# A change to a kernel

A Trainium2 kernel in raw Bass. Each change is traced through the code before it is run; then its result is given, and at the end why.

## The inputs

From the reference program:

~~~python
kernel_name = 'mk_gnn_preln_d4_gnn_r32_6e41b1'
~~~

The reference program's inputs, by name, type and shape:

~~~text
x: float32 [3125, 64]
src: int32 [103125]
dst: int32 [103125]
edge_attr_64: float32 [103125, 64]
edge_weight: float32 [103125]
edge_weight_n2: float32 [103125]
L0_gnn_W: float32 [64, 64]
L0_gnn_b: float32 [64]
L0_gnn_eps: float32 []
L1_gnn_W: float32 [64, 64]
L1_gnn_b: float32 [64]
L2_gnn_W: float32 [64, 64]
L2_gnn_b: float32 [64]
L2_gnn_deg_coeff: float32 [2]
L2_gnn_coeff_param: float32 [3]
L2_gnn_scale_param: float32 [1]
L3_gnn_W1: float32 [64, 128]
L3_gnn_b1: float32 [128]
L3_gnn_W2: float32 [128, 64]
L3_gnn_b2: float32 [64]
L3_gnn_bn_gamma: float32 [64]
L3_gnn_bn_beta: float32 [64]
~~~

## The kernel

This version passes the check below. Parts that the changes do not touch are left out, as marked.

~~~python
import numpy as np
import concourse.bass as bass
from concourse import mybir
from contextlib import ExitStack
N = 3125
E = 103125
D = 64
P = 128
HID = 128
NB = -(-N // P)
NP_ = NB * P
GROUP = 8 * P
NG = -(-E // GROUP)
NT = -(-E // P)
TPP = 7
WIN = 8
A = 8
BW = -(-N // A)
NPAIR = -(-N // (WIN * 4 * 2))
NWIN = NPAIR * 8
ROWS = A * BW
NOWHERE = 8191
BATCH = 3
NTP = NT + BATCH
LN_EPS = 1e-5
BN_EPS = 1e-5
COS_EPS = 1e-8
RING = 5
MOST = 2048
def gnn(nc, x_in, src_g, dst_g, src_t, dst_t, dst_n, ew_t, ew2_t, edge_attr,
        w0T, b0, eps0, w1T, b1, w2, b2, deg_coeff, coeff_param, scale_param,
        w3a, b3a, w3b, b3b, bn_gamma, bn_beta, out):
    f32, bf16, f16, i32 = mybir.dt.float32, mybir.dt.bfloat16, mybir.dt.float16, mybir.dt.int32
    ALU, ACT, AX = mybir.AluOpType, mybir.ActivationFunctionType, mybir.AxisListType
    ds = bass.ds
    ctx = ExitStack()
    with ctx:
        def sb(name, shape, dt=f32):
            return ctx.enter_context(nc.sbuf_tensor(name, shape, dt))
        def pb(name, shape):
            return ctx.enter_context(nc.psum_tensor(name, shape, f32))
        def sem(name):
            return ctx.enter_context(nc.semaphore(name))
        table = [nc.dram_tensor(f"node_table{n}", [NP_, D], f32) for n in range(3)]
        base_T = nc.dram_tensor("base_T", [NP_, ROWS], f32)
        count = nc.dram_tensor("count", [NP_, NP_], f16)
        tile_lo_d = nc.dram_tensor("tile_lo_d", [TPP * P], f32)
        tile_hi_d = nc.dram_tensor("tile_hi_d", [TPP * P], f32)
        ranges_d = nc.dram_tensor("ranges_d", [NG, 10], i32)
        deg_d = nc.dram_tensor("deg_d", [NP_], f32)
        inv_norm_d = nc.dram_tensor("inv_norm_d", [NP_], f32)
# ... lines 52 to 58 left out
        ident = sb("ident", [P, P])
# ... lines 60 to 64 left out
        group_lo = sb("group_lo", [NG, 8])
        group_hi = sb("group_hi", [NG, 8])
        group_ends = sb("group_ends", [NG, 2])
        window_row = sb("window_row", [P, 2])
        ends_f = sb("ends_f", [NG, 10])
        ends_i = sb("ends_i", [NG, 10], i32)
        x = sb("x", [P, NB, D])
        h = sb("h", [P, NB, D])
        xc = sb("xc", [P, NB, D])
        hT = sb("hT", [D, NP_])
        acc = sb("acc", [P, NB + 1, P])
        stat = sb("stat", [P, 4, NB])
        rdeg = sb("rdeg", [P, NB])
        deg_rows = sb("deg_rows", [NB, P])
        inv_row = sb("inv_row", [NB, P])
        idx = sb("idx", [P, 2, 8], i32)
        gathered = sb("gathered", [P, 2, 8 * D])
        ea = sb("ea", [P, 2, 8 * D])
        msg_ea = sb("msg_ea", [P, 2, 8, 2 * D])
        onehot = sb("onehot", [P, 2, GROUP])
# ... lines 85 to 90 left out
        deg_out = sb("deg_out", [NWIN // 4, 4, WIN])
        w0 = sb("w0", [D, D])
        w1 = sb("w1", [P, D])
        w2s = sb("w2s", [D, D])
        w3 = sb("w3", [P, HID])
        w3ea = sb("w3ea", [P, HID])
        many = sb("many", [NB, P])
        many_blocks = sb("many_blocks", [NB, 1])
        gather_i = sb("gather_i", [1, 1], i32)
        w3o = sb("w3o", [HID, D])
        b_bc = sb("b_bc", [P, 3, D])
        b3a_c = sb("b3a_c", [HID, 1])
        col64 = sb("col64", [D, 8])
        coef = sb("coef", [P, 24])
        zero_bf = sb("zero_bf", [P, P], bf16)
        zeros = sb("zeros", [P, BW + 1])
        arena = sb("arena", [P, max(NP_ + 4 * RING * BW, NTP * 4 * A // 2)])
        def prep(n, dt=f32):
            v = arena[:, n * TPP * P:(n + 1) * TPP * P]
            return v if dt == f32 else v.bitcast(dt)
        edge_values = arena[:, 0:NTP * 4 * A // 2].bitcast(bf16).rearrange("p (t c a) -> p t c a", c=4, a=A)
        acc_flat = acc[:, :, :].rearrange("p b n -> p (b n)")
        x_flat, h_flat, xc_flat = (t[:, :, :].rearrange("p b d -> p (b d)") for t in (x, h, xc))
        inv_bc = arena[:, 0:NP_]
        rings = arena[:, NP_:NP_ + 4 * RING * BW].rearrange("p (r s w) -> p r s w", r=4, s=RING)
        base_in, clamp_t, pos_t, neg_t = (rings[:, r] for r in range(4))
        count_tiles = arena[:, 0:RING * NP_ // 2].bitcast(f16).rearrange("p (s n) -> p s n", s=RING)
        sums = arena[:, RING * NP_ // 2:RING * NP_ // 2 + NP_]
        h_parts = arena[:, RING * NP_ // 2 + NP_:RING * NP_ // 2 + 3 * NP_ // 2].bitcast(f16).rearrange("p (b c) -> p b c", b=NB)
        stage_count = stage[:, :, :].bitcast(f16)[0:D, :, 0:BW]
        hidden = onehot[:, 0, :].rearrange("p (s n) -> p s n", s=2)
        win_ps = pb("win_ps", [P, 2, 512])
        agg_ps = pb("agg_ps", [P, 2, 512])
        misc = pb("misc", [P, 4, 512])
        misc_flat = misc[:, :, :].rearrange("p a b -> p (a b)")
        cos_ps = [win_ps[:, 0, 0:BW], win_ps[:, 1, 0:BW], agg_ps[:, 0, 0:BW], agg_ps[:, 1, 0:BW], misc[:, 3, 0:BW]]
        prop_ps = misc[0:D, 2, 0:BW]
        sum_ps = [win_ps[:, 0, :], win_ps[:, 1, :], agg_ps[:, 0, :], agg_ps[:, 1, :], misc[:, 0, :], misc[:, 1, :],
                  misc[:, 2, 0:NP_ - 6 * 512]]
        names = ("dst_nat_in edges_in tiles_in coef_in weights_in nodes_in bounds_st bounds_ld ranges_st ranges_ld "
                 "iota_made bounds_ok ranges_ok ident_ok rhs_ones zero_ok prep_sp_z prep_sp "
                 "tables_ok var_ready std_ready h_ready table_st tr_ready tr_taken z_ready mm_ready "
                 "idx_ready msg_added msg_ready oh_ready agg_done agg_taken pass_done "
                 "in_window_ok visit_ready visit_done win_done staged deg_parts_ok "
                 "deg_mm deg_copied deg_st deg_ld rdeg_ok "
                 "wh_ready norm2_ready norm_ready inv_ready inv_tr inv_copied inv_st inv_ld "
                 "cos_ready pn_ready sub_done clamp_ready tb_ready gain_ready prop_done prop_taken "
                 "prop_tr hid_ready hid_act out_ready out_act bn_var bn_std bn_done bn_tr "
                 "x_ready out_st dve_seq act_seq count_pad many_ok many_mm gather_ok acc_cleared "
                 "parts_seq parts_ready count_used sum_done sums_ready").split()
        s = {n: sem(n) for n in names}
        gather_in = [sem(f"gather_in{i}") for i in range(2)]
        group_done = [sem(f"group_done{i}") for i in range(2)]
        ea_in = [sem(f"ea_in{i}") for i in range(2)]
        stage_st = [sem(f"stage_st{i}") for i in range(4)]
        count_ld = [sem(f"count_ld{i}") for i in range(RING)]
        base_ld = [sem(f"base_ld{i}") for i in range(RING)]
        block = ctx.enter_context(nc.Block())
        HALF = [NG - NG // 2, NG // 2]
        TR_GROUPS = -(-NB // 4)
        def bc(ap, axis, n):
            shape = list(ap.shape)
            shape.insert(axis, n)
            return ap.unsqueeze(axis).to_broadcast(shape)
        def masked(eng, value, mask):
            low = nc.s_assert_within(value & mask, 0, mask, skip_runtime_bounds_check_because="it is masked")
            return eng.snap(low)
        def load_ranges(eng, regs, it):
            eng.reg_load(regs, ranges[0:1, ds(it * 10, 10)])
            most = (NB - 1, NB) + 4 * (NT - 1, NT)
            return [eng.snap(r, min_val=0, max_val=m) for r, m in zip(regs, most)]
        def load_choice(eng):
            eng.wait_ge(s["gather_ok"], 1)
            return eng.value_load(gather_i[0:1, 0:1], min_val=0, max_val=NB * P * P)
        @block.sync
        def _(sp):
            sp.dma_start(prep(0, i32), dst_n).then_inc(s["dst_nat_in"], 16)
            sp.dma_start(x[:, 0:NB - 1, :], x_in[0:(NB - 1) * P, :].rearrange("(b p) d -> p b d", p=P)).then_inc(s["nodes_in"], 16)
            sp.wait_ge(s["zero_ok"], 1)
            sp.dma_start(x[0:N - (NB - 1) * P, NB - 1, :], x_in[(NB - 1) * P:N, :]).then_inc(s["nodes_in"], 16)
            for n, (a, dt) in enumerate(((dst_t, i32), (src_t, i32), (dst_g, i32), (ew_t, f32), (ew2_t, f32))):
                sp.dma_start(prep(1 + n, dt)[:, 0:a.shape[1]], a).then_inc(s["tiles_in"], 16)
            sp.dma_start(src_group[:, :], src_g).then_inc(s["edges_in"], 16)
            for n, a in enumerate((deg_coeff, coeff_param, scale_param, eps0)):
                at = (0, 2, 5, 6)[n]
                sp.dma_start(coef[:, at:at + a.shape[1]], a.partition_broadcast(P)).then_inc(s["coef_in"], 16)
            sp.wait_ge(s["bounds_ok"], 1)
            for d, t in ((tile_lo_d, tile_lo), (tile_hi_d, tile_hi)):
                sp.dma_start(d[:].rearrange("(p t) -> p t", t=TPP), t[:, :]).then_inc(s["bounds_st"], 16)
            sp.wait_ge(s["bounds_st"], 32)
            for d, n, g in ((tile_lo_d, 6, group_lo), (tile_hi_d, 7, group_hi)):
                sp.dma_start(prep(n), d[:].rearrange("(o t) -> o t", o=1).partition_broadcast(P)).then_inc(s["bounds_ld"], 16)
                sp.dma_start(g[:, :], d[0:NG * 8].rearrange("(g t) -> g t", t=8)).then_inc(s["bounds_ld"], 16)
            sp.wait_ge(s["ranges_ok"], 1)
# ... lines 185 to 188 left out
            for k in range(4):
                sp.dma_start(base_T[NWIN * WIN + k * rows:NWIN * WIN + (k + 1) * rows, :].rearrange("r (a b) -> (r a) b", a=A),
                             zeros[0:rows * A, 0:BW]).then_inc(stage_st[k], 16)
                sp.dma_start(count[NWIN * WIN + k * rows:NWIN * WIN + (k + 1) * rows, 0:ROWS].rearrange("r (a b) -> r a b", a=A),
                             zeros[0:rows * A, :].bitcast(f16)[:, 0:BW]).then_inc(stage_st[k], 16)
# ... lines 194 to 203 left out
            def store_table(n):
                sp.wait_ge(s["h_ready"], n + 1)
                sp.dma_start(table[(0, 1, None, 2)[n]][:, :].rearrange("(b p) d -> p b d", p=P), h[:, :, :]).then_inc(s["table_st"], 16)
            store_table(0)
            def load_ea(it, first_edge, half):
                sp.wait_ge(s["msg_ready"], it + 1)
                sp.dma_start(ea[:, half, :],
                             edge_attr[ds(first_edge, GROUP), :].rearrange("(p t) d -> p (t d)", p=P)).then_inc(ea_in[half], 16)
            def store_windows(it):
                for k in range(4):
                    sp.wait_ge(s["staged"], it * 4 + k + 3)
                    sp.dma_start(base_T[ds(it * 32 + k * WIN, WIN), :].rearrange("d (a b) -> a d b", a=A),
                                 stage[D:P, k, :]).then_inc(stage_st[k], 16)
                    sp.dma_start(count[ds(it * 32 + k * WIN, WIN), 0:ROWS].rearrange("d (a b) -> a d b", a=A),
                                 stage_count[:, k, :]).then_inc(stage_st[k], 16)
# ... lines 219 to 232 left out
            def source_sums(layer, n):
                with sp.If(gather > 0):
                    store_table(n)
                with sp.Else():
                    with sp.Fori(0, NB // RING) as i:
                        for k in range(RING):
                            sp.wait_ge(s["count_used"], i * RING + layer * NB + k + 1)
                            sp.dma_start_transpose(count_tiles[:, k, :], count[:, ds(i * (RING * P) + k * P, P)]).then_inc(count_ld[k], 16)
                    sp.sem_inc(s["table_st"], 16)
            for k in range(4):
                sp.wait_ge(stage_st[k], 32 * (2 * NPAIR + 1))
            sp.wait_ge(s["count_pad"], 16)
            source_sums(0, 1)
            sp.wait_ge(s["inv_copied"], 1)
            sp.dma_start(inv_norm_d[:].rearrange("(b p) -> b p", p=P), inv_row[:, :]).then_inc(s["inv_st"], 16)
            sp.wait_ge(s["inv_st"], 16)
            sp.dma_start(inv_bc, inv_norm_d[:].rearrange("(o n) -> o n", o=1).partition_broadcast(P)).then_inc(s["inv_ld"], 16)
            with sp.Fori(0, A) as a:
                for k in range(NB):
                    sp.wait_ge(s["gain_ready"], a * NB + k + 1)
                    sp.dma_start(base_in[:, k % RING, :], base_T[k * P:(k + 1) * P, ds(a * BW, BW)]).then_inc(base_ld[k % RING], 16)
            sp.wait_ge(s["prop_done"], A * NB + RING)
            source_sums(1, 3)
            sp.wait_ge(s["x_ready"], 1)
            sp.dma_start(out[0:(NB - 1) * P, :].rearrange("(b p) d -> p b d", p=P), x[:, 0:NB - 1, :]).then_inc(s["out_st"], 16)
            sp.dma_start(out[(NB - 1) * P:N, :], x[0:N - (NB - 1) * P, NB - 1, :]).then_inc(s["out_st"], 16)
            sp.wait_ge(s["out_st"], 32)
        @block.gpsimd
        def _(gp):
            acc_i = acc_flat.bitcast(i32)
            nc.gpsimd.iota(row_of_i[:, :], [[0, 1]], base=0, channel_multiplier=1).then_inc(s["iota_made"], 1)
            nc.gpsimd.iota(acc_i[:, 0:NP_], [[1, NP_]], base=0, channel_multiplier=0).then_inc(s["iota_made"], 1)
            gp.sem_inc(s["tb_ready"], RING)
            gp.wait_ge(s["edges_in"], 16)
            groups = gp.alloc_register("gp_groups")
            gp.reg_mov(groups, 0)
            def gather_group(p, it, half, use):
                if p == 0:
                    gp.wait_ge(s["msg_added"], it + 1)
                else:
                    gp.wait_ge(group_done[half], HALF[half] * p + 1 + use)
                nc.gpsimd.tensor_copy(idx[:, half, :], src_group[:, ds(it * 8, 8)]).then_inc(s["idx_ready"], 1)
                gp.wait_ge(s["idx_ready"], p * NG + it + 1 if isinstance(it, int) else gp.snap(groups, min_val=0) + 1)
                gp.reg_add(groups, groups, 1)
                for j in range(8):
                    nc.gpsimd.indirect_dma_start(
                        gathered[:, half, j * D:(j + 1) * D], None, table[p][:, :],
                        bass.IndirectOffsetOnAxis(ap=idx[:, half, j:j + 1], axis=0)).then_inc(gather_in[half], 16)
            def gather_pass(p):
                gp.wait_ge(s["table_st"], 16 * (p + 1))
                with gp.Fori(0, NG // 2) as i:
                    gather_group(p, i * 2, 0, i)
                    gather_group(p, i * 2 + 1, 1, i)
                gather_group(p, NG - 1, 0, NG // 2)
            gather_pass(0)
            gather = load_choice(gp)
            with gp.If(gather > 0):
                gather_pass(1)
            with gp.Fori(0, A) as a:
                for k in range(NB):
                    gp.wait_ge(base_ld[k % RING], (a * (NB // RING) + k // RING + 1) * 16)
                    gp.wait_ge(s["clamp_ready"], a * NB + k + 1)
                    nc.gpsimd.tensor_tensor(base_in[:, k % RING, :], base_in[:, k % RING, :],
                                            clamp_t[:, k % RING, :], ALU.mult).then_inc(s["tb_ready"], 1)
            with gp.If(gather > 0):
                gather_pass(2)
        @block.scalar
        def _(act):
            done = [0]
            def link(ins):
                done[0] += 1
                ins.then_inc(s["act_seq"], 1)
                act.wait_ge(s["act_seq"], done[0])
            act.sem_inc(s["staged"], 2)
            act.sem_inc(s["msg_ready"], 2)
            def std(n):
                act.wait_ge(s["var_ready"], n + 1)
                nc.scalar.activation(stat[:, 2, :], stat[:, 1, :], ACT.Sqrt).then_inc(s["std_ready"], 1)
            std(0)
            act.wait_ge(s["prep_sp_z"], 1)
            for v in (prep(5)[:, 0:NT], coef[:, 7:8]):
                link(nc.scalar.activation(v, v, ACT.Abs))
                link(nc.scalar.activation(v, v, ACT.Exp, scale=-1.0))
                link(nc.scalar.activation(v, v, ACT.Ln, bias=1.0))
            nc.scalar.activation(coef[:, 2:5], coef[:, 2:5], ACT.Exp).then_inc(s["prep_sp"], 1)
            def take_transposed(n):
                for q in range(TR_GROUPS):
                    w = min(4, NB - 4 * q) * P
                    act.wait_ge(s["tr_ready"], n * TR_GROUPS + q + 1)
                    nc.scalar.copy(hT[:, q * 512:q * 512 + w], misc[0:D, q % 3, 0:w]).then_inc(s["tr_taken"], 1)
            take_transposed(0)
            def relu_group(it, half, use):
                act.wait_ge(ea_in[half], use * 16 + 16)
                act.wait_ge(s["msg_added"], it + 3)
                nc.scalar.copy(msg_ea[:, half, :, D:2 * D], ea[:, half, :].rearrange("p (t d) -> p t d", d=D))
                nc.scalar.activation(msg_ea[:, half, :, 0:D], msg_ea[:, half, :, 0:D], ACT.Relu).then_inc(s["msg_ready"], 1)
            def take_windows(it, first, end):
                for k in range(first, end):
                    act.wait_ge(s["win_done"], it * 4 + k + 1)
                    nc.scalar.copy(deg_parts[:, ds(it * 4 + k, 1)], win_ps[0:D, k % 2, BW:BW + 1])
                    act.wait_ge(stage_st[k], it * 32 + 32)
                    nc.scalar.copy(stage_count[:, k, :], win_ps[0:D, k % 2, 0:BW])
                    nc.scalar.copy(stage[D:P, k, :], win_ps[D:P, k % 2, 0:BW]).then_inc(s["staged"], 1)
# ... lines 336 to 343 left out
            for it in range(2 * NPAIR + 1, NG):
                relu_group(it, it % 2, it // 2)
            act.wait_ge(s["deg_mm"], 1)
            nc.scalar.copy(deg_out[:, :, :].rearrange("w j d -> w (j d)"), win_ps[0:NWIN // 4, 0, 0:4 * WIN]).then_inc(s["deg_copied"], 1)
            gather = load_choice(act)
            def take_sums(layer):
                with act.If(gather > 0):
                    pass
                with act.Else():
                    for j in range(0, 7, 2):
                        act.wait_ge(s["sum_done"], layer * 7 + j + 1)
                        w = sum_ps[j].shape[-1]
                        nc.scalar.copy(sums[:, j * 512:j * 512 + w], sum_ps[j]).then_inc(s["sums_ready"], 1)
            std(1)
            take_transposed(1)
            take_sums(0)
            std(2)
            take_transposed(2)
            act.wait_ge(s["norm2_ready"], 1)
            nc.scalar.activation(stat[:, 1, :], stat[:, 0, :], ACT.Sqrt).then_inc(s["norm_ready"], 1)
            take_transposed(3)
            act.wait_ge(s["inv_tr"], 1)
            nc.scalar.copy(inv_row[:, :], misc[0:NB, 3, 0:P]).then_inc(s["inv_copied"], 1)
            with act.Fori(0, A) as a:
                for k in range(NB):
                    n = a * NB + k
                    act.wait_ge(s["cos_ready"], n + 1)
                    act.wait_ge(s["prop_done"], n + 1)
                    nc.scalar.activation(pos_t[:, k % RING, :], cos_ps[k % RING], ACT.Relu, scale=coef[:, 12:13])
                    nc.scalar.activation(neg_t[:, k % RING, :], cos_ps[k % RING], ACT.Relu, scale=coef[:, 13:14]).then_inc(s["pn_ready"], 1)
                act.wait_ge(s["prop_done"], a * NB + NB + RING)
                nc.scalar.copy(acc_flat[0:D, ds(a * BW, BW)], prop_ps).then_inc(s["prop_taken"], 1)
            std(3)
            take_sums(1)
            for q in range(TR_GROUPS):
                w = min(4, NB - 4 * q) * P
                act.wait_ge(s["hid_ready"], q + 1)
                if q >= 2:
                    act.wait_ge(s["out_ready"], q - 1)
                nc.scalar.activation(hidden[:, q % 2, 0:w], misc[:, q % 2, 0:w], ACT.Relu, bias=b3a_c[:, :]).then_inc(s["hid_act"], 1)
                act.wait_ge(s["out_ready"], q + 1)
                nc.scalar.activation(hT[:, q * 512:q * 512 + w], misc[0:D, 2 + q % 2, 0:w], ACT.Identity, bias=col64[:, 0:1]).then_inc(s["out_act"], 1)
            act.wait_ge(s["bn_var"], 1)
            nc.scalar.activation(col64[:, 5:6], col64[:, 4:5], ACT.Sqrt).then_inc(s["bn_std"], 1)
        @block.vector
        def _(dve):
            done = [0]
            def link(ins):
                done[0] += 1
                ins.then_inc(s["dve_seq"], 1)
                dve.wait_ge(s["dve_seq"], done[0])
# ... lines 395 to 413 left out
            def layernorm_relu(n):
                link(v.tensor_reduce(stat[:, 0, :], x[:, :, :], AX.X, ALU.add))
                link(v.tensor_scalar(stat[:, 0, :], stat[:, 0, :], 1.0 / D, None, ALU.mult))
                link(v.tensor_tensor(xc[:, :, :], x[:, :, :], bc(stat[:, 0, :], 2, D), ALU.subtract))
                link(v.tensor_tensor(h_flat, xc_flat, xc_flat, ALU.mult))
                link(v.tensor_reduce(stat[:, 1, :], h[:, :, :], AX.X, ALU.add))
                v.tensor_scalar(stat[:, 1, :], stat[:, 1, :], 1.0 / D, LN_EPS, ALU.mult, ALU.add).then_inc(s["var_ready"], 1)
                dve.wait_ge(s["std_ready"], n + 1)
                link(v.reciprocal(stat[:, 3, :], stat[:, 2, :]))
                v.scalar_tensor_tensor(h[:, :, :], xc[:, :, :], 0.0, bc(stat[:, 3, :], 2, D), ALU.max, ALU.mult).then_inc(s["h_ready"], 1)
                dve.wait_ge(s["h_ready"], n + 1)
# ... lines 425 to 441 left out
            v.tensor_scalar(coef[:, 9:10], coef[:, 5:6], 0.0, None, ALU.max)
            v.tensor_copy(coef[:, 7:8], coef[:, 5:6]).then_inc(s["prep_sp_z"], 1)
            link(v.tensor_scalar(chunk, src_f, float(BW), None, ALU.is_ge))
            for a in range(2, A):
# ... lines 446 to 451 left out
                link(v.tensor_copy(base_parts[:, :, c], z))
                if c < 2:
                    link(v.tensor_tensor(z, z, base_parts[:, :, c], ALU.subtract))
            link(v.tensor_tensor(coef[:, 7:8], coef[:, 7:8], coef[:, 9:10], ALU.add))
            link(v.tensor_reduce(coef[:, 8:9], coef[:, 2:5], AX.X, ALU.add))
            link(v.reciprocal(coef[:, 8:9], coef[:, 8:9]))
            link(v.tensor_tensor(coef[:, 7:8], coef[:, 7:8], coef[:, 8:9], ALU.mult))
            link(v.tensor_scalar(coef[:, 12:15], coef[:, 2:5], coef[:, 7:8], None, ALU.mult))
            v.tensor_scalar(coef[:, 15:16], coef[:, 6:7], 1.0, None, ALU.add)
            link(v.tensor_scalar(coef[:, 13:14], coef[:, 13:14], -1.0, None, ALU.mult))
            dve.wait_ge(s["bounds_ld"], 64)
            lo_bc, hi_bc, hit, cand = prep(6)[0:NG, 0:NT], prep(7)[0:NG, 0:NT], prep(8)[0:NG, 0:NT], prep(9)[0:NG, 0:NT]
            v.tensor_reduce(group_ends[:, 0:1], group_lo[:, :], AX.X, ALU.min)
            link(v.tensor_reduce(group_ends[:, 1:2], group_hi[:, :], AX.X, ALU.max))
            link(v.tensor_copy(ends_i[:, 0:2], group_ends[:, :]))
            link(v.tensor_scalar(ends_i[:, 0:2], ends_i[:, 0:2], 7, None, ALU.arith_shift_right))
            link(v.tensor_copy(ends_f[:, 0:2], ends_i[:, 0:2]))
            v.tensor_scalar(ends_f[:, 0:1], ends_f[:, 0:1], float(NB - 1), None, ALU.min)
            v.tensor_scalar(ends_f[:, 1:2], ends_f[:, 1:2], 1.0, float(NB), ALU.add, ALU.min)
# ... lines 471 to 493 left out
            dve.sem_inc(s["gain_ready"], RING)
# ... lines 495 to 504 left out
            def take_agg(n, rows, signal):
                sums = acc[0:rows, ds(dve.snap(prev, min_val=0, max_val=NB), 1), :]
                buf = masked(dve, (n + 1), 1)
                dve.wait_ge(s["agg_done"], n + 1)
                dve.wait_ge(s["agg_taken"], n + 1)
                v.tensor_tensor(sums, sums, agg_ps[0:rows, ds(buf, 1), 0:P], ALU.add).then_inc(signal, 1)
            def onehots(it, first, end, rows):
                with dve.Fori(first, end) as b:
                    n = dve.snap(aggs, min_val=0)
                    buf = masked(dve, n, 1)
                    v.tensor_tensor(onehot[:, ds(buf, 1), :].rearrange("p o (t n) -> p (o t) n", t=8),
                                    bc(iota_node[:, ds(b * P, P)], 1, 8),
                                    bc(dst_group[:, ds(it * 8, 8)], 2, P), ALU.is_equal).then_inc(s["oh_ready"], 1)
                    take_agg(n, rows, s["agg_taken"])
                    dve.reg_mov(prev, b)
                    dve.reg_add(aggs, aggs, 1)
# ... lines 521 to 534 left out
            def add_group(it, half, use):
                dve.wait_ge(group_done[half], use + 1)
                dve.wait_ge(gather_in[half], use * P + P)
                dve.wait_ge(ea_in[half], use * 16 + 16)
                v.tensor_tensor(msg_ea[:, half, :, 0:D], gathered[:, half, :].rearrange("p (t d) -> p t d", d=D),
                                ea[:, half, :].rearrange("p (t d) -> p t d", d=D), ALU.add).then_inc(s["msg_added"], 1)
            def group(p, it, half, use, windows):
                r = load_ranges(dve, regs, it)
                onehots(it, r[0], r[1], P if p == 0 else D)
                for k in range(4 if windows else 0):
                    window_visits(it, k, r[2 + 2 * k], r[3 + 2 * k])
                    if k == 0:
                        add_group(it + 1, 1 - half, use + half)
                if p == 0 and not windows and it + 1 < NG:
                    add_group(it + 1, 1 - half, use + half)
# ... lines 550 to 581 left out
            def source_sums(layer):
                with dve.If(gather > 0):
                    v.memset(acc_flat[0:D, :], 0.0).then_inc(s["acc_cleared"], 1)
                    dve.wait_ge(s["acc_cleared"], layer + 1)
                    edge_pass(layer + 1)
                    v.memset(sums[D:P, :], 0.0)
                    v.tensor_copy(sums[0:D, :], acc_flat[0:D, 0:NP_]).then_inc(s["sums_ready"], 7)
                with dve.Else():
                    v.tensor_copy(h_parts[:, :, 0:D], h[:, :, :]).then_inc(s["parts_seq"], 1)
                    dve.wait_ge(s["parts_seq"], 2 * layer + 1)
                    v.tensor_tensor(xc[:, :, :], h[:, :, :], h_parts[:, :, 0:D], ALU.subtract).then_inc(s["parts_seq"], 1)
                    dve.wait_ge(s["parts_seq"], 2 * layer + 2)
                    v.tensor_scalar(h_parts[:, :, D:P], xc[:, :, :], float(MOST), None, ALU.mult).then_inc(s["parts_ready"], 1)
                    for j in range(1, 7, 2):
                        dve.wait_ge(s["sum_done"], layer * 7 + j + 1)
                        v.tensor_copy(sums[:, j * 512:(j + 1) * 512], sum_ps[j]).then_inc(s["sums_ready"], 1)
# ... lines 598 to 603 left out
            layernorm_relu(2)
            dve.wait_ge(s["mm_ready"], 3)
            v.tensor_tensor(h[:, :, :], node_ps, bc(b_bc[:, 2, :], 1, NB), ALU.add).then_inc(s["wh_ready"], 1)
            dve.wait_ge(s["wh_ready"], 1)
            link(v.tensor_tensor(xc_flat, h_flat, h_flat, ALU.mult))
            v.tensor_reduce(stat[:, 0, :], xc[:, :, :], AX.X, ALU.add).then_inc(s["norm2_ready"], 1)
            dve.wait_ge(s["norm_ready"], 1)
            link(v.tensor_scalar(stat[:, 1, :], stat[:, 1, :], 1e-30, None, ALU.max))
            v.reciprocal(stat[:, 2, :], stat[:, 1, :]).then_inc(s["inv_ready"], 1)
            dve.wait_ge(s["inv_ld"], 16)
            def clamp(a, k):
                dve.wait_ge(s["tb_ready"], a * NB + k + 1)
                v.tensor_scalar(clamp_t[:, k % RING, :], inv_bc[:, ds(a * BW, BW)], stat[:, 2, k:k + 1], 1.0 / COS_EPS,
                                ALU.mult, ALU.min).then_inc(s["clamp_ready"], 1)
            def combine(a, k):
                dve.wait_ge(s["pn_ready"], a * NB + k + 1)
                pos = pos_t[:, k % RING, :]
                v.tensor_tensor(pos, pos, neg_t[:, k % RING, :], ALU.subtract).then_inc(s["sub_done"], 1)
                dve.wait_ge(s["tb_ready"], a * NB + k + 1 + RING)
                dve.wait_ge(s["sub_done"], a * NB + k + 1)
                v.tensor_tensor(pos, pos, base_in[:, k % RING, :], ALU.mult).then_inc(s["gain_ready"], 1)
            with dve.Fori(0, A) as a:
                for step in range(NB + 2):
                    if step < NB:
                        clamp(a, step)
                    if step >= 2:
                        combine(a, step - 2)
            link(v.scalar_tensor_tensor(x_flat, h_flat, coef[:, 14:15], x_flat, ALU.mult, ALU.add))
            dve.wait_ge(s["prop_tr"], 1)
            link(v.tensor_tensor(x[:, :, :], x[:, :, :], node_ps, ALU.add))
            layernorm_relu(3)
            source_sums(1)
            dve.wait_ge(s["out_act"], TR_GROUPS)
            nodes, cen, sq = hT[:, 0:N], acc_flat[0:D, 0:N], arena[0:D, 0:N]
            link(v.tensor_reduce(col64[:, 3:4], nodes, AX.X, ALU.add))
            link(v.tensor_scalar(col64[:, 3:4], col64[:, 3:4], 1.0 / N, None, ALU.mult))
# ... lines 640 to 650 left out
        def _(pe):
# ... lines 652 to 656 left out
            pe.sem_inc(s["prop_done"], RING)
# ... lines 658 to 661 left out
            def transpose_nodes(n):
                for q in range(TR_GROUPS):
                    if n * TR_GROUPS + q >= 3:
                        pe.wait_ge(s["tr_taken"], n * TR_GROUPS + max(q - 2, 0))
                    for b in range(4 * q, min(4 * q + 4, NB)):
                        last = nc.tensor.transpose(misc[0:D, q % 3, (b % 4) * P:(b % 4 + 1) * P], h[:, b, :], ident[:, :])
                    last.then_inc(s["tr_ready"], 1)
            def node_product(w):
                for b in range(NB):
                    last = mm(misc_flat[:, b * D:(b + 1) * D], lhsT=hT[:, b * P:(b + 1) * P], rhs=w[:, :], start=True, stop=True)
                last.then_inc(s["mm_ready"], 1)
# ... lines 673 to 715 left out
            def edge_pass(p):
                n_pairs = NPAIR if p == 0 else NG // 2
                with pe.Fori(0, n_pairs) as i:
                    group(p, i * 2, 0, i, p == 0)
                    group(p, i * 2 + 1, 1, i, p == 0)
                for it in range(2 * n_pairs, NG):
                    group(p, it, it % 2, it // 2, False)
# ... lines 723 to 738 left out
            def source_sums(layer):
                with pe.If(gather > 0):
                    edge_pass(layer + 1)
                with pe.Else():
                    pe.wait_ge(s["parts_ready"], layer + 1)
                    pe.wait_ge(s["tr_taken"], (2, 4)[layer] * TR_GROUPS)
                    for j in range(7):
                        w = sum_ps[j].shape[-1]
                        mm(sum_ps[j], lhsT=zero_bf[:, :], rhs=zeros[:, 0:w // 2].bitcast(bf16), start=True, stop=False)
                    with pe.Fori(0, NB // RING) as i:
                        for k in range(RING):
                            pe.wait_ge(count_ld[k], i * 16 + 16 * (NB // RING * layer + 1))
                            for j in range(7):
                                w = sum_ps[j].shape[-1]
                                last = mm(sum_ps[j], lhsT=h_parts[:, ds(i * RING + k, 1), :].rearrange("p o m -> p (o m)"),
                                          rhs=count_tiles[:, k, j * 512:j * 512 + w], start=False, stop=False)
                            last.then_inc(s["count_used"], 1)
                    for j in range(7):
                        mm(sum_ps[j][:, 0:1], lhsT=zero_bf[:, :], rhs=zero_bf[:, 0:1], start=False, stop=True).then_inc(s["sum_done"], 1)
                pe.wait_ge(s["sums_ready"], 7 * layer + 7)
            source_sums(0)
            pe.wait_ge(s["tr_taken"], 2 * TR_GROUPS)
            for b in range(NB):
                mm(misc_flat[:, b * D:(b + 1) * D], lhsT=hT[:, b * P:(b + 1) * P], rhs=w1[0:D, :], start=True, stop=False)
                last = mm(misc_flat[:, b * D:(b + 1) * D], lhsT=sums[:, b * P:(b + 1) * P], rhs=w1[:, :], start=False, stop=True)
            last.then_inc(s["mm_ready"], 1)
            pe.wait_ge(s["h_ready"], 3)
            transpose_nodes(2)
            pe.wait_ge(s["tr_taken"], 3 * TR_GROUPS)
            node_product(w2s)
            pe.wait_ge(s["wh_ready"], 1)
            transpose_nodes(3)
            pe.wait_ge(s["inv_ready"], 1)
            pe.wait_ge(s["tr_taken"], 4 * TR_GROUPS)
            nc.tensor.transpose(misc[0:NB, 3, 0:P], stat[:, 2, :], ident[:, :]).then_inc(s["inv_tr"], 1)
            pe.wait_ge(s["inv_copied"], 1)
            def propagate(a, k):
                if k == 0:
                    pe.wait_ge(s["prop_taken"], a + 1)
                pe.wait_ge(s["gain_ready"], a * NB + k + 1 + RING)
                mm(prop_ps, lhsT=h[:, k, :], rhs=pos_t[:, k % RING, :], start=k == 0, stop=k == NB - 1).then_inc(s["prop_done"], 1)
            pe.sem_inc(s["prop_taken"], 1)
            with pe.Fori(0, A) as a:
                for step in range(NB + 3):
                    if step < NB:
                        mm(cos_ps[step % RING], lhsT=hT[:, step * P:(step + 1) * P], rhs=hT[:, ds(a * BW, BW)],
                           start=True, stop=True).then_inc(s["cos_ready"], 1)
                    if step >= 3:
                        propagate(a, step - 3)
            pe.wait_ge(s["prop_taken"], A + 1)
            for b in range(NB):
                last = nc.tensor.transpose(misc_flat[:, b * D:(b + 1) * D], acc_flat[0:D, b * P:(b + 1) * P], ident[0:D, 0:D])
            last.then_inc(s["prop_tr"], 1)
            source_sums(1)
            for q in range(TR_GROUPS):
                w = min(4, NB - 4 * q) * P
                if q >= 2:
                    pe.wait_ge(s["hid_act"], q - 1)
                mm(misc[:, q % 2, 0:w], lhsT=w3[:, :], rhs=sums[:, q * 512:q * 512 + w], start=True, stop=False)
                mm(misc[:, q % 2, 0:w], lhsT=w3ea[D:P, :], rhs=acc_flat[D:P, q * 512:q * 512 + w], start=False, stop=True).then_inc(s["hid_ready"], 1)
                pe.wait_ge(s["hid_act"], q + 1)
                if q >= 2:
                    pe.wait_ge(s["out_act"], q - 1)
                mm(misc[0:D, 2 + q % 2, 0:w], lhsT=w3o[:, :], rhs=hidden[:, q % 2, 0:w], start=True, stop=True).then_inc(s["out_ready"], 1)
            pe.wait_ge(s["bn_done"], 1)
            for b in range(NB):
                last = nc.tensor.transpose(misc_flat[:, b * D:(b + 1) * D], acc_flat[0:D, b * P:(b + 1) * P], ident[0:D, 0:D])
            last.then_inc(s["bn_tr"], 1)
def _by_group(a, pad=None):
    whole = (NG - 1) * GROUP
    tail = a[E - GROUP:].copy()
    if pad is not None:
        tail[:whole - (E - GROUP)] = pad
    full = np.concatenate([a[:whole], tail])
    return np.ascontiguousarray(full.reshape(NG, P, 8).transpose(1, 0, 2).reshape(P, NG * 8))
def _by_tile(a, pad):
    full = np.full(NT * P, pad, a.dtype)
    full[:E] = a
    return np.ascontiguousarray(full.reshape(NT, P).T)
def _natural(a, pad):
    full = np.full(TPP * P * P, pad, a.dtype)
    full[:E] = a
    return full.reshape(P, TPP * P)
def kernel(x, src, dst, edge_attr_64, edge_weight, edge_weight_n2, L0_gnn_W, L0_gnn_b, L0_gnn_eps,
# ... lines 823 to 846 left out
    args = {k: nc.dram_tensor(f"{k}_dram", a.shape, mybir.dt.from_np(a.dtype), kind="ExternalInput").ap()
            for k, a in inputs.items()}
    out = nc.dram_tensor("out_dram", (N, D), mybir.dt.float32, kind="ExternalOutput").ap()
# ... lines 850 to 853 left out
~~~

## The check

Each version is built for the chip and then run in the instruction-level simulator with its race detector on. The run must end, and the outputs must be finite and agree with the reference within bounds. A version can fail by a data race, a semaphore race, a deadlock, NaN or inf, wrong values, a read of memory that it has not written, or a refusal by the build. The simulator fills memory that was never written with NaN and refuses most reads of bytes that still belong to an earlier tile.

## Change 1, to the kernel above

~~~diff
--- before.py
+++ after.py
@@ -25,6 +25,7 @@
 LN_EPS = 1e-5
 BN_EPS = 1e-5
 COS_EPS = 1e-8
+UNIT = 256.0
 RING = 5
 MOST = 2048
 def gnn(nc, x_in, src_g, dst_g, src_t, dst_t, dst_n, ew_t, ew2_t, edge_attr,
@@ -71,7 +72,7 @@
         x = sb("x", [P, NB, D])
         h = sb("h", [P, NB, D])
         xc = sb("xc", [P, NB, D])
-        hT = sb("hT", [D, NP_])
+        hT_all = sb("hT_all", [P, NP_])
         acc = sb("acc", [P, NB + 1, P])
         stat = sb("stat", [P, 4, NB])
         rdeg = sb("rdeg", [P, NB])
@@ -97,6 +98,8 @@
         many = sb("many", [NB, P])
         many_blocks = sb("many_blocks", [NB, 1])
         gather_i = sb("gather_i", [1, 1], i32)
+        short = sb("short", [P, 1])
+        short_i = sb("short_i", [1, 1], i32)
         w3o = sb("w3o", [HID, D])
         b_bc = sb("b_bc", [P, 3, D])
         b3a_c = sb("b3a_c", [HID, 1])
@@ -117,6 +120,11 @@
         count_tiles = arena[:, 0:RING * NP_ // 2].bitcast(f16).rearrange("p (s n) -> p s n", s=RING)
         sums = arena[:, RING * NP_ // 2:RING * NP_ // 2 + NP_]
         h_parts = arena[:, RING * NP_ // 2 + NP_:RING * NP_ // 2 + 3 * NP_ // 2].bitcast(f16).rearrange("p (b c) -> p b c", b=NB)
+        unit = arena[:, 0:NP_].rearrange("p (b c) -> p b c", b=NB)
+        hT = hT_all[0:D, :]
+        unit_hi = hT_all[:, 0:NP_ // 2].bitcast(f16)
+        unit_lo = hT_all[:, NP_ // 2:NP_].bitcast(f16)
+        unit_hi_lo = onehot[:, :, :].rearrange("p s n -> p (s n)")[:, 0:NP_ // 2].bitcast(f16)
         stage_count = stage[:, :, :].bitcast(f16)[0:D, :, 0:BW]
         hidden = onehot[:, 0, :].rearrange("p (s n) -> p s n", s=2)
         win_ps = pb("win_ps", [P, 2, 512])
@@ -137,6 +145,7 @@
                  "cos_ready pn_ready sub_done clamp_ready tb_ready gain_ready prop_done prop_taken "
                  "prop_tr hid_ready hid_act out_ready out_act bn_var bn_std bn_done bn_tr "
                  "x_ready out_st dve_seq act_seq count_pad many_ok many_mm gather_ok acc_cleared "
+                 "short_ok short_mm clamp_ok unit_ready hi_ready unit_done "
                  "parts_seq parts_ready count_used sum_done sums_ready").split()
         s = {n: sem(n) for n in names}
         gather_in = [sem(f"gather_in{i}") for i in range(2)]
@@ -159,6 +168,9 @@
             eng.reg_load(regs, ranges[0:1, ds(it * 10, 10)])
             most = (NB - 1, NB) + 4 * (NT - 1, NT)
             return [eng.snap(r, min_val=0, max_val=m) for r, m in zip(regs, most)]
+        def load_clamped(eng):
+            eng.wait_ge(s["clamp_ok"], 1)
+            return eng.value_load(short_i[0:1, 0:1], min_val=0, max_val=P * NB * NB)
         def load_choice(eng):
             eng.wait_ge(s["gather_ok"], 1)
             return eng.value_load(gather_i[0:1, 0:1], min_val=0, max_val=NB * P * P)
@@ -243,10 +255,12 @@
                 sp.wait_ge(stage_st[k], 32 * (2 * NPAIR + 1))
             sp.wait_ge(s["count_pad"], 16)
             source_sums(0, 1)
-            sp.wait_ge(s["inv_copied"], 1)
-            sp.dma_start(inv_norm_d[:].rearrange("(b p) -> b p", p=P), inv_row[:, :]).then_inc(s["inv_st"], 16)
-            sp.wait_ge(s["inv_st"], 16)
-            sp.dma_start(inv_bc, inv_norm_d[:].rearrange("(o n) -> o n", o=1).partition_broadcast(P)).then_inc(s["inv_ld"], 16)
+            clamped = load_clamped(sp)
+            with sp.If(clamped > 0):
+                sp.wait_ge(s["inv_copied"], 1)
+                sp.dma_start(inv_norm_d[:].rearrange("(b p) -> b p", p=P), inv_row[:, :]).then_inc(s["inv_st"], 16)
+                sp.wait_ge(s["inv_st"], 16)
+                sp.dma_start(inv_bc, inv_norm_d[:].rearrange("(o n) -> o n", o=1).partition_broadcast(P)).then_inc(s["inv_ld"], 16)
             with sp.Fori(0, A) as a:
                 for k in range(NB):
                     sp.wait_ge(s["gain_ready"], a * NB + k + 1)
@@ -288,12 +302,14 @@
             gather = load_choice(gp)
             with gp.If(gather > 0):
                 gather_pass(1)
-            with gp.Fori(0, A) as a:
-                for k in range(NB):
-                    gp.wait_ge(base_ld[k % RING], (a * (NB // RING) + k // RING + 1) * 16)
-                    gp.wait_ge(s["clamp_ready"], a * NB + k + 1)
-                    nc.gpsimd.tensor_tensor(base_in[:, k % RING, :], base_in[:, k % RING, :],
-                                            clamp_t[:, k % RING, :], ALU.mult).then_inc(s["tb_ready"], 1)
+            clamped = load_clamped(gp)
+            with gp.If(clamped > 0):
+                with gp.Fori(0, A) as a:
+                    for k in range(NB):
+                        gp.wait_ge(base_ld[k % RING], (a * (NB // RING) + k // RING + 1) * 16)
+                        gp.wait_ge(s["clamp_ready"], a * NB + k + 1)
+                        nc.gpsimd.tensor_tensor(base_in[:, k % RING, :], base_in[:, k % RING, :],
+                                                clamp_t[:, k % RING, :], ALU.mult).then_inc(s["tb_ready"], 1)
             with gp.If(gather > 0):
                 gather_pass(2)
         @block.scalar
@@ -361,18 +377,33 @@
             take_transposed(2)
             act.wait_ge(s["norm2_ready"], 1)
             nc.scalar.activation(stat[:, 1, :], stat[:, 0, :], ACT.Sqrt).then_inc(s["norm_ready"], 1)
-            take_transposed(3)
-            act.wait_ge(s["inv_tr"], 1)
-            nc.scalar.copy(inv_row[:, :], misc[0:NB, 3, 0:P]).then_inc(s["inv_copied"], 1)
-            with act.Fori(0, A) as a:
-                for k in range(NB):
-                    n = a * NB + k
-                    act.wait_ge(s["cos_ready"], n + 1)
-                    act.wait_ge(s["prop_done"], n + 1)
-                    nc.scalar.activation(pos_t[:, k % RING, :], cos_ps[k % RING], ACT.Relu, scale=coef[:, 12:13])
-                    nc.scalar.activation(neg_t[:, k % RING, :], cos_ps[k % RING], ACT.Relu, scale=coef[:, 13:14]).then_inc(s["pn_ready"], 1)
-                act.wait_ge(s["prop_done"], a * NB + NB + RING)
-                nc.scalar.copy(acc_flat[0:D, ds(a * BW, BW)], prop_ps).then_inc(s["prop_taken"], 1)
+            clamped = load_clamped(act)
+            with act.If(clamped > 0):
+                take_transposed(3)
+                act.wait_ge(s["inv_tr"], 1)
+                nc.scalar.copy(inv_row[:, :], misc[0:NB, 3, 0:P]).then_inc(s["inv_copied"], 1)
+                with act.Fori(0, A) as a:
+                    for k in range(NB):
+                        n = a * NB + k
+                        act.wait_ge(s["cos_ready"], n + 1)
+                        act.wait_ge(s["prop_done"], n + 1)
+                        nc.scalar.activation(pos_t[:, k % RING, :], cos_ps[k % RING], ACT.Relu, scale=coef[:, 12:13])
+                        nc.scalar.activation(neg_t[:, k % RING, :], cos_ps[k % RING], ACT.Relu, scale=coef[:, 13:14]).then_inc(s["pn_ready"], 1)
+                    act.wait_ge(s["prop_done"], a * NB + NB + RING)
+                    nc.scalar.copy(acc_flat[0:D, ds(a * BW, BW)], prop_ps).then_inc(s["prop_taken"], 1)
+            with act.Else():
+                for q in range(TR_GROUPS):
+                    at, w = q * 512, min(4, NB - 4 * q) * P
+                    act.wait_ge(s["tr_ready"], 3 * TR_GROUPS + q + 1)
+                    nc.scalar.copy(unit_hi[:, at:at + w], misc[:, q % 3, 0:w]).then_inc(s["hi_ready"], 1)
+                    nc.scalar.copy(unit_hi_lo[0:D, at:at + w], misc[0:D, q % 3, 0:w]).then_inc(s["tr_taken"], 1)
+                with act.Fori(0, A) as a:
+                    for k in range(NB):
+                        act.wait_ge(s["cos_ready"], a * NB + k + 1)
+                        act.wait_ge(s["prop_done"], a * NB + k + 1)
+                        nc.scalar.activation(pos_t[:, k % RING, :], cos_ps[k % RING], ACT.Relu, scale=coef[:, 16:17]).then_inc(s["pn_ready"], 1)
+                    act.wait_ge(s["prop_done"], a * NB + NB + RING)
+                    nc.scalar.copy(acc_flat[0:D, ds(a * BW, BW)], prop_ps).then_inc(s["prop_taken"], 1)
             std(3)
             take_sums(1)
             for q in range(TR_GROUPS):
@@ -458,6 +489,12 @@
             link(v.tensor_tensor(coef[:, 7:8], coef[:, 7:8], coef[:, 8:9], ALU.mult))
             link(v.tensor_scalar(coef[:, 12:15], coef[:, 2:5], coef[:, 7:8], None, ALU.mult))
             v.tensor_scalar(coef[:, 15:16], coef[:, 6:7], 1.0, None, ALU.add)
+            v.tensor_tensor(coef[:, 16:17], coef[:, 12:13], coef[:, 13:14], ALU.subtract)
+            v.tensor_tensor(coef[:, 17:18], coef[:, 12:13], coef[:, 13:14], ALU.min)
+            link(v.tensor_tensor(coef[:, 18:19], coef[:, 12:13], coef[:, 13:14], ALU.is_ge))
+            link(v.tensor_scalar(coef[:, 18:19], coef[:, 18:19], 2.0, -1.0, ALU.mult, ALU.add))
+            v.tensor_scalar(coef[:, 16:17], coef[:, 16:17], 1.0 / UNIT ** 2, None, ALU.mult)
+            link(v.scalar_tensor_tensor(coef[:, 17:18], coef[:, 17:18], 1.0 / UNIT ** 2, coef[:, 18:19], ALU.mult, ALU.mult))
             link(v.tensor_scalar(coef[:, 13:14], coef[:, 13:14], -1.0, None, ALU.mult))
             dve.wait_ge(s["bounds_ld"], 64)
             lo_bc, hi_bc, hit, cand = prep(6)[0:NG, 0:NT], prep(7)[0:NG, 0:NT], prep(8)[0:NG, 0:NT], prep(9)[0:NG, 0:NT]
@@ -610,7 +647,10 @@
             dve.wait_ge(s["norm_ready"], 1)
             link(v.tensor_scalar(stat[:, 1, :], stat[:, 1, :], 1e-30, None, ALU.max))
             v.reciprocal(stat[:, 2, :], stat[:, 1, :]).then_inc(s["inv_ready"], 1)
-            dve.wait_ge(s["inv_ld"], 16)
+            link(v.tensor_scalar(stat[:, 0, :], stat[:, 1, :], COS_EPS ** 0.5 * 1.0001, None, ALU.is_lt))
+            v.tensor_reduce(short[:, :], stat[:, 0, :], AX.X, ALU.add).then_inc(s["short_ok"], 1)
+            dve.wait_ge(s["short_mm"], 1)
+            v.tensor_copy(short_i[:, :], win_ps[0:1, 0, 0:1]).then_inc(s["clamp_ok"], 1)
             def clamp(a, k):
                 dve.wait_ge(s["tb_ready"], a * NB + k + 1)
                 v.tensor_scalar(clamp_t[:, k % RING, :], inv_bc[:, ds(a * BW, BW)], stat[:, 2, k:k + 1], 1.0 / COS_EPS,
@@ -622,12 +662,41 @@
                 dve.wait_ge(s["tb_ready"], a * NB + k + 1 + RING)
                 dve.wait_ge(s["sub_done"], a * NB + k + 1)
                 v.tensor_tensor(pos, pos, base_in[:, k % RING, :], ALU.mult).then_inc(s["gain_ready"], 1)
-            with dve.Fori(0, A) as a:
-                for step in range(NB + 2):
-                    if step < NB:
-                        clamp(a, step)
-                    if step >= 2:
-                        combine(a, step - 2)
+            def weigh(a, k):
+                dve.wait_ge(s["pn_ready"], a * NB + k + 1)
+                pos = pos_t[:, k % RING, :]
+                v.scalar_tensor_tensor(pos, cos_ps[k % RING], coef[:, 17:18], pos, ALU.mult, ALU.add).then_inc(s["sub_done"], 1)
+            def gain(a, k):
+                dve.wait_ge(base_ld[k % RING], (a * (NB // RING) + k // RING + 1) * 16)
+                dve.wait_ge(s["sub_done"], a * NB + k + 1)
+                pos = pos_t[:, k % RING, :]
+                v.tensor_tensor(pos, pos, base_in[:, k % RING, :], ALU.mult).then_inc(s["gain_ready"], 1)
+            clamped = load_clamped(dve)
+            with dve.If(clamped > 0):
+                dve.wait_ge(s["inv_ld"], 16)
+                with dve.Fori(0, A) as a:
+                    for step in range(NB + 2):
+                        if step < NB:
+                            clamp(a, step)
+                        if step >= 2:
+                            combine(a, step - 2)
+            with dve.Else():
+                v.tensor_scalar(stat[:, 3, :], stat[:, 2, :], UNIT, None, ALU.mult).then_inc(s["unit_ready"], 1)
+                dve.wait_ge(s["unit_ready"], 1)
+                for half in (unit[:, :, 0:D], unit[:, :, D:P]):
+                    v.tensor_tensor(half, h[:, :, :], bc(stat[:, 3, :], 2, D), ALU.mult).then_inc(s["unit_ready"], 1)
+                v.tensor_scalar(xc_flat, h_flat, coef[:, 18:19], None, ALU.mult)
+                for q in range(TR_GROUPS):
+                    at, w = q * 512, min(4, NB - 4 * q) * P
+                    dve.wait_ge(s["hi_ready"], q + 1)
+                    v.tensor_tensor(unit_hi_lo[D:P, at:at + w], misc[D:P, q % 3, 0:w], unit_hi[D:P, at:at + w], ALU.subtract)
+                    v.tensor_tensor(unit_lo[:, at:at + w], misc[:, q % 3, 0:w], unit_hi[:, at:at + w], ALU.subtract).then_inc(s["unit_done"], 1)
+                with dve.Fori(0, A) as a:
+                    for step in range(NB + 1):
+                        if step < NB:
+                            weigh(a, step)
+                        if step >= 1:
+                            gain(a, step - 1)
             link(v.scalar_tensor_tensor(x_flat, h_flat, coef[:, 14:15], x_flat, ALU.mult, ALU.add))
             dve.wait_ge(s["prop_tr"], 1)
             link(v.tensor_tensor(x[:, :, :], x[:, :, :], node_ps, ALU.add))
@@ -766,25 +835,47 @@
             transpose_nodes(2)
             pe.wait_ge(s["tr_taken"], 3 * TR_GROUPS)
             node_product(w2s)
-            pe.wait_ge(s["wh_ready"], 1)
-            transpose_nodes(3)
-            pe.wait_ge(s["inv_ready"], 1)
-            pe.wait_ge(s["tr_taken"], 4 * TR_GROUPS)
-            nc.tensor.transpose(misc[0:NB, 3, 0:P], stat[:, 2, :], ident[:, :]).then_inc(s["inv_tr"], 1)
-            pe.wait_ge(s["inv_copied"], 1)
-            def propagate(a, k):
+            pe.wait_ge(s["short_ok"], 1)
+            mm(win_ps[0:1, 0, 0:1], lhsT=short[:, :], rhs=short[:, :], start=True, stop=True).then_inc(s["short_mm"], 1)
+            def propagate(a, k, wh):
                 if k == 0:
                     pe.wait_ge(s["prop_taken"], a + 1)
                 pe.wait_ge(s["gain_ready"], a * NB + k + 1 + RING)
-                mm(prop_ps, lhsT=h[:, k, :], rhs=pos_t[:, k % RING, :], start=k == 0, stop=k == NB - 1).then_inc(s["prop_done"], 1)
+                mm(prop_ps, lhsT=wh[:, k, :], rhs=pos_t[:, k % RING, :], start=k == 0, stop=k == NB - 1).then_inc(s["prop_done"], 1)
             pe.sem_inc(s["prop_taken"], 1)
-            with pe.Fori(0, A) as a:
-                for step in range(NB + 3):
-                    if step < NB:
-                        mm(cos_ps[step % RING], lhsT=hT[:, step * P:(step + 1) * P], rhs=hT[:, ds(a * BW, BW)],
-                           start=True, stop=True).then_inc(s["cos_ready"], 1)
-                    if step >= 3:
-                        propagate(a, step - 3)
+            clamped = load_clamped(pe)
+            with pe.If(clamped > 0):
+                transpose_nodes(3)
+                pe.wait_ge(s["tr_taken"], 4 * TR_GROUPS)
+                nc.tensor.transpose(misc[0:NB, 3, 0:P], stat[:, 2, :], ident[:, :]).then_inc(s["inv_tr"], 1)
+                pe.wait_ge(s["inv_copied"], 1)
+                with pe.Fori(0, A) as a:
+                    for step in range(NB + 3):
+                        if step < NB:
+                            mm(cos_ps[step % RING], lhsT=hT[:, step * P:(step + 1) * P], rhs=hT[:, ds(a * BW, BW)],
+                               start=True, stop=True).then_inc(s["cos_ready"], 1)
+                        if step >= 3:
+                            propagate(a, step - 3, h)
+            with pe.Else():
+                pe.wait_ge(s["unit_ready"], 3)
+                for q in range(TR_GROUPS):
+                    if q >= 3:
+                        pe.wait_ge(s["tr_taken"], 3 * TR_GROUPS + q - 2)
+                        pe.wait_ge(s["unit_done"], q - 2)
+                    for b in range(4 * q, min(4 * q + 4, NB)):
+                        last = nc.tensor.transpose(misc[:, q % 3, (b % 4) * P:(b % 4 + 1) * P], unit[:, b, :], ident[:, :])
+                    last.then_inc(s["tr_ready"], 1)
+                pe.wait_ge(s["tr_taken"], 4 * TR_GROUPS)
+                pe.wait_ge(s["unit_done"], TR_GROUPS)
+                with pe.Fori(0, A) as a:
+                    for step in range(NB + 3):
+                        if step < NB:
+                            for half, last_half in ((unit_hi, False), (unit_lo, True)):
+                                last = mm(cos_ps[step % RING], lhsT=unit_hi_lo[:, step * P:(step + 1) * P],
+                                          rhs=half[:, ds(a * BW, BW)], start=not last_half, stop=last_half)
+                            last.then_inc(s["cos_ready"], 1)
+                        if step >= 3:
+                            propagate(a, step - 3, xc)
             pe.wait_ge(s["prop_taken"], A + 1)
             for b in range(NB):
                 last = nc.tensor.transpose(misc_flat[:, b * D:(b + 1) * D], acc_flat[0:D, b * P:(b + 1) * P], ident[0:D, 0:D])
~~~

### Trace

1. Hunks in order.
   - Constant `UNIT = 256.0`.
   - `hT` becomes a view of `hT_all [P, NP_]`.
   - New SBUF tensors `short [P,1]` and `short_i [1,1]`.
   - Views: `unit` (arena 0:3200), `unit_hi`/`unit_lo` (f16 halves of `hT_all`), `unit_hi_lo` (f16 over `onehot`).
   - Semaphores `short_ok short_mm clamp_ok unit_ready hi_ready unit_done`.
   - `load_clamped`.
   - SP: the inverse-norm round trip goes under `If`.
   - Pool: the product loop goes under `If`.
   - ACT: the old loop goes under `If`; an `Else` splits the transposes and does one Relu per block.
   - DVE: coef columns 16 to 18, the shortness test, `weigh`, `gain`, and the `Else` path.
   - PE: the `short` matmul, an `If` with the old path, an `Else` with f16 products; `propagate` takes `wh`.

2. Sizes: NB=25, NP_=3200, BW=391, RING=5, TR_GROUPS=7. `unit_hi` is 1600 fp32 columns, thus 3200 f16; `unit_lo` is the next 1600. `unit_hi_lo` takes 1600 of `onehot`'s 2048 columns. The block slice reaches 8*391=3128, inside 3200. The allocator reserves bytes on all partitions anyway, so `hT_all` adds almost nothing.

3. The branch flag. DVE links the `is_lt` on `stat[:, 0]`; ACT's Sqrt read of that column ended before `norm_ready`. The reduce increments `short_ok`. PE multiplies `short` by itself into `win_ps[0:1, 0, 0:1]`, at most 128*25*25=80000, equal to `max_val`. Bank 0 was last used by layer 0's sums, and PE waited for `sums_ready` 7 before that point. DVE copies it to `short_i` and signals `clamp_ok`. Every engine waits for 1 before loading, and PE rewrites bank 0 as `cos_ps[0]` only afterwards. All five engines therefore see one finished value.

4. Could a wait before the flag need something behind it? SP reaches it after `source_sums(0, 1)`, Pool after `gather_pass(1)`, ACT after `norm_ready`, PE after `node_product(w2s)`. The chain is `mm_ready` 3, `wh_ready`, `norm2_ready`, `norm_ready`, `short_ok`, `short_mm`, `clamp_ok`; none lies behind a flag load. The removed PE waits on `wh_ready` and `inv_ready` are covered, because `short_ok` comes from a later instruction of the strict-FIFO DVE queue and the linked `is_lt` stands between. No cycle.

5. Which branch runs? `is_lt` tests 1.0001e-4. A product of norms below 1e-8 needs one norm below 1e-4, so zero short nodes means no clamp applies. A zero padding row would only choose the old path.

6. The clamped branch keeps its old statements. `inv_ready` is implied as in step 4, SP's DMA chain and Pool's loop take the same flag, and `inv_ld` moves into DVE's `If`.

7. `Else`, building `unit`. Arena 0:3200 held `count_tiles`; PE finished reading before `mm_ready` 2. `unit_ready` goes to 1, is awaited, then the two halves raise it to 3, which PE awaits. Each `unit[:, b, :]` is 128 wide, so the fp32 transpose puts the features on partitions 0:64 and again on 64:128.

8. Transpose groups. q=0,1,2 use misc banks 0,1,2, whose earlier content DVE read before `wh_ready`. At q=3 PE waits `tr_taken >= 22` and `unit_done >= 1`, exactly group 0's two consumers. At q=6 it waits 25 and 4, group 3 on bank 0. `tr_taken` ends at 28, which `source_sums(1)` expects. ACT overwrites `hT` bytes only after `tr_ready` 22, which follows `node_product(w2s)` on PE; matmuls complete in order.

9. Two readers of one bank. After `hi_ready`, ACT copies `misc[0:D, q % 3]` while DVE first reads `misc[D:P, q % 3]`, then `misc[:, q % 3]`. The first pair is in different quadrants. Can the second DVE read meet ACT's copy? No semaphore orders them. The Trainium skill (PSUM page) warns that ScalarE and VectorE reads on one bank and quadrant collide too. By that page's neighbour on cost, ACT's 512 columns take about (172+512)/1.2 = 570 ns; DVE's first read takes about (120+512)/0.96 = 658 ns. ACT is normally issued first and finishes before DVE's second read, though this is timing and not an ordering. Both are reads, so no bytes race; whether the detector objects to unordered reads of a bank is not printed. This stays open as a risk.

10. Output bytes there: ACT writes `unit_hi_lo[0:D]`, DVE writes `[D:P]`, disjoint. DVE subtracts an SBUF input from one PSUM input, which is legal. PE waits `tr_taken` 28 and `unit_done` 7, so all four pieces and the earlier unsignalled `xc_flat` write on the DVE queue are complete. `onehot`'s edge-pass readers were earlier PE matmuls.

11. The cosine product: lhsT is [hi; lo], rhs is [hi; hi], then [lo; lo]. The sum is hi·hi + lo·hi + hi·lo + lo·lo, the full product, times 65536. The start flag goes only with the first of the two. Unit entries are at most 256, inside f16.

12. Ring counts. Block 0: `prop_done` starts at 5, so ACT passes for n=0..4; n=5 needs 6, propagate 0 done, and slot 0 is free. `weigh` waits `pn_ready`, so ACT's read of that bank is over. At step 5 PE rewrites `cos_ps[0]`; propagate(1) at step 4 waited for `gain_ready` 7, hence `weigh(0)` is long done. At the end, propagate(24) precedes the next `a`. `gain` waits `base_ld` (a*5+k//5+1)*16: for a=7, k=24 that is 640 = 40 loads of slot 4. SP's reload needs `gain_ready`, incremented by that reader. `sub_done` orders `weigh` before `gain`. SP's first loads come after `clamp_ok`, so the overlaid count tiles are dead.

13. Values. c0 and c1 come from Exp and a positive factor. For c0 ≥ c1: relu((c0-c1)s)+c1 s gives c0 s or c1 s. For c0 < c1 the result is negated, and `xc = h * coef18` with -1 restores it. Columns 16 and 17 are read after the link of `is_ge`, and column 13 is negated only later. Left-out lines might use coef 16 to 18; nothing printed does.

14. Afterwards: `prop_taken` reaches A+1 in both branches, and `xc` is next written after `prop_tr`. SP's wait `A * NB + RING` precedes reuse of arena 0:8000. ACT writes `hidden` after `hid_ready`, past every read of `unit_hi_lo`.

15. Forecast: pass. The riskiest accesses are the overlaid `hT_all` and `onehot` writes, closed by `pe.wait_ge(s["unit_done"], TR_GROUPS)` with `tr_taken`; the remaining doubt is the unordered ACT and DVE reads of one misc bank, a possible B.

Verdict before the run: it passes the check (chance of passing: 76 in 100).

### Result

The version failed with a data race.

~~~text
PsumBankConflict: PSUM bank conflict (core 0): DVE READ(misc) and the earlier Activation READ(misc) both use PSUM bank 4, partitions 0-31, and nothing orders them: the earlier instruction is Activation instruction #1417 and engine DVE is only synchronized with Activation instructions through #1416.
Prior Instruction I-1620 : ACT TensorCopy out=[dt.float16@onehot_set:[[4096, 64], [1, 512]]] in=[dt.float32@misc_set:[[2048, 64], [1, 512]]]  update:S[tr_taken]++1
Current Instruction I-3571 : DVE TensorTensor out=[dt.float16@hT_all_set+3200:[[6400, 128], [1, 512]]] in=[dt.float32@misc_set:[[2048, 128], [1, 512]], dt.float16@hT_all_set:[[6400, 128], [1, 512]]] op=AluOpType.subtract  update:S[unit_done]++1
~~~

## Trying a fix

Step 9 of the trace names this pair. ACT's second copy of a group, `misc[0:D, q % 3]` into `unit_hi_lo` (I-1620, Activation #1417, increments `tr_taken`), meets DVE's `unit_lo` subtract over 128 partitions (I-3571); `hi_ready` covers only #1416. DVE needs a `tr_taken` wait before that subtract.

~~~diff
--- before.py
+++ after.py
@@ -691,4 +691,5 @@
                     dve.wait_ge(s["hi_ready"], q + 1)
                     v.tensor_tensor(unit_hi_lo[D:P, at:at + w], misc[D:P, q % 3, 0:w], unit_hi[D:P, at:at + w], ALU.subtract)
+                    dve.wait_ge(s["tr_taken"], 3 * TR_GROUPS + q + 1)
                     v.tensor_tensor(unit_lo[:, at:at + w], misc[:, q % 3, 0:w], unit_hi[:, at:at + w], ALU.subtract).then_inc(s["unit_done"], 1)
                 with dve.Fori(0, A) as a:
~~~

Before this branch `tr_taken` is 21, so 21 + q + 1 counts exactly ACT's second copy of group q. Later increments come from the same ACT queue, after the counted ones. That copy waits on nothing that DVE signals for group q, so no cycle arises. The earlier DVE read of `misc[D:P]` keeps other quadrants than ACT's. The remaining risk is a fault in the later f16 products or left-out lines, which this stop hid. Chance of passing: 84 in 100.

The patched version passed the check.

The run confirms the cause and shows no second fault that the check finds; the patched version was not run on a chip. The patch cures the fault: DVE's full-height read now follows ACT's second copy of the same group. It gives up only the overlap of those two accesses. DVE's first subtraction, on `misc[D:P]`, may still run beside that copy, in other quadrants, and the check accepts this.

## Why change 1 failed

The check requires an order between any two engines' accesses to one PSUM bank and quadrant, two reads included. The Trainium skill's PSUM page agrees for the chip: ScalarE and VectorE reads there at once raise `PSUM_COLLISION` and mostly return wrong data, so the values read can be wrong when the two overlap (not run). Before the change, `take_transposed(3)` made ACT the one reader of these groups.

The trace in hindsight. Step 9 went wrong. It found this very pair and wrote "No semaphore orders them", then set it aside with a timing estimate and "Both are reads, so no bytes race; whether the detector objects to unordered reads of a bank is not printed". The skill page cited in that step includes reads against reads, so the step should have ended in a forecast of failure.

The margin was also taken only at 512 columns. For the last group, one block of 128, the same formulas give (172+128)/1.2 = 250 ns against (120+128)/0.96 = about 258 ns, almost no gap. Those formulas stand on the VectorE page.

Step 15 ranked the deliberate overlays above this pair. Step 10 cleared disjoint outputs and said nothing of the shared bank. The counts in steps 8 and 12 recount correctly.

To carry over. When a change has ACT and DVE both read one PSUM bank, check that a semaphore orders the two reads wherever they share a quadrant, in either direction. If DVE reads last, its wait must cover ACT's last read there, not only an earlier one. Treat an unordered read pair as a conflict rather than weigh it by timing.
